# A change to a kernel

A Trainium2 kernel in raw Bass. Each change is traced through the code before it is run; then its result is given, and at the end why.

## The inputs

The reference program's inputs, by name, type and shape:

~~~text
x: float32 [8, 100, 2048]
ctx_4096: float32 [8, 722, 2048]
g_xattn: float32 [1]
g_ffn: float32 [1]
L0_ffn_qweight: int32 [2048, 1536]
L0_ffn_weight_scale: float32 [2048, 1]
L0_ffn_weight_zero_point: float32 [2048, 1]
L0_ffn_bias: float32 [2048]
~~~

## The kernel

This version passes the check below. Parts that the changes do not touch are left out, as marked.

~~~python
from contextlib import ExitStack
import concourse.bass as bass
from concourse import mybir
F32 = mybir.dt.float32
F32R = mybir.dt.float32r
F16 = mybir.dt.float16
I32 = mybir.dt.int32
U16 = mybir.dt.uint16
ALU = mybir.AluOpType
ACT = mybir.ActivationFunctionType
AX = mybir.AxisListType
EPS = 1e-5
X_SCALE = 256.0
BIAS16 = 1024 + 32
def flamingo_block(nc, x, ctx_in, g_xattn, g_ffn, qweight, wscale, wzero, wbias, out):
    B, R, D = x.shape
    K = ctx_in.shape[1]
    N, WP = qweight.shape
    P = 128
    CH = D // P
    GW = K // 2
    assert K % 2 == 0 and GW <= 512 and R <= P
    ROWS = [P, P, GW - 2 * P] * 2
    FIRST = [0, P, 2 * P, GW, GW + P, GW + 2 * P]
    NT = len(ROWS)
    NCH = D // 512
    G4 = D // 4
    LAST = B - 1
    RING = 5
    AHEAD = 3
    MW = GW + GW % 2
    NB = N // 512
    MT = -(-B * R // P)
    MROWS = [min(P, B * R - m * P) for m in range(MT)]
    RT = 4
    EARLY = (LAST * R) // P
    TAIL = MROWS[-1]
    STRIPS = P // 32
    assert TAIL <= 32 and CH % STRIPS == 0 and EARLY == MT - 2
    with ExitStack() as stack:
        def sb(name, shape, dt=F32):
            return stack.enter_context(nc.sbuf_tensor(name, shape, dt))
        def psum(name, shape):
            return stack.enter_context(nc.psum_tensor(name, shape, F32))
        def sem(name):
            return stack.enter_context(nc.semaphore(name))
        x1_dram = nc.dram_tensor("x1_scratch", (B, R, D), F32, kind="Internal").ap()
        rows_dram = nc.dram_tensor("rows_scratch", (B * R, D), F32, kind="Internal").ap()
        rs_dram = nc.dram_tensor("rs_scratch", (B * R, 1), F32, kind="Internal").ap()
        x1_rows = x1_dram.rearrange("b r d -> (b r) d")
        out_rows = out.rearrange("b r n -> (b r) n")
# ... lines 52 to 56 left out
        xa = sb("xa", [P, D])
        xres = sb("xres", [P, D])
        rows = sb("rows", [P, D])
        E = sb("E", [P, 2, GW])
        pT = sb("pT", [P, NT, R])
        ident = sb("ident", [P, P])
        ident16 = sb("ident16", [P, P], F16)
        fold = sb("fold", [P, 32])
        stats = sb("stats", [P, 2, NCH, 6])
        mr = sb("mr", [P, 2, 2])
        ln = sb("ln", [P, 2, 4])
        half = sb("half", [P, 1])
        soft = sb("soft", [P, 2, 4])
        cent = sb("cent", [P, 2])
        rsum = sb("rsum", [P, 2])
        rs_all = sb("rs_all", [P, MT])
        gates = sb("gates", [P, 2])
        tg = sb("tg", [P, 3])
        extra = raw[:, (LAST - 2) % 3, :, :]
        def region(par, t, n=1):
            return raw[:, (LAST - 1 + par) % 3, t:t + n, :].rearrange("p t d -> p (t d)")
        wraw = [region(0, k)[:, 0:WP].bitcast(I32) for k in range(2)]
        unp = [region(0, 2)[:, k * 1024:(k + 1) * 1024].bitcast(U16).rearrange("p (j g) -> p j g", j=4) for k in range(2)]
        WT = [region(0, 3, 2).bitcast(F16).rearrange("p (c n) -> p c n", c=CH),
              region(1, 2, 2).bitcast(F16).rearrange("p (c n) -> p c n", c=CH)]
        wn = [xa[:, k * 1024:(k + 1) * 1024].bitcast(F16) for k in range(2)]
        parts = E[:, :, :].rearrange("p g k -> p (g k)")[:, 0:512]
        scB, bB, cB = (extra[:, 2 + k, :] for k in range(3))
        xrow = [xa, extra[:, 5, :]]
        xT = [b.bitcast(F16).rearrange("p (h c r) -> p h c r", h=2, c=CH)
              for b in (extra[:, 0, :], extra[:, 1, :], region(0, 5), region(1, 0), region(1, 1), xres[:, :])] + [xT_tail]
        x1t = [region(1, 4)[:, k * 512:(k + 1) * 512] for k in range(4)]
        ot = [region(1, 5)[:, k * 512:(k + 1) * 512] for k in range(4)]
        S = psum("S", [P, 2, 512])
        pv = [psum(f"pv{n}", [P, 512]) for n in range(NCH)]
        T = [psum(f"T{k}", [P, 512]) for k in range(2)] + pv[0:2]
        ACC = [S[:, 0, :], S[:, 1, :]] + [b[:, :] for b in pv]
        NA = len(ACC)
# ... lines 95 to 110 left out
        s_out = [sem(f"s_out{k}") for k in range(4)]
# ... lines 112 to 116 left out
        s_free = [sem(f"s_free{k}") for k in range(4)]
        s_pad = sem("s_pad")
        s_qhi = sem("s_qhi")
        s_khi = sem("s_khi")
        s_scores = sem("s_scores")
        s_nmax = sem("s_nmax")
        s_exp = sem("s_exp")
        s_rcp = sem("s_rcp")
        s_coef = sem("s_coef")
        s_pvt = sem("s_pvt")
        s_pv = sem("s_pv")
        s_x1 = sem("s_x1")
        s_stat = [sem(f"s_stat{k}") for k in range(2)]
        s_aggr = [sem(f"s_aggr{k}") for k in range(2)]
        s_var = sem("s_var")
        s_pow = sem("s_pow")
        s_nt = sem("s_nt")
        s_rstd = [sem(f"s_rstd{k}") for k in range(2)]
        s_q = sem("s_q")
# ... lines 136 to 145 left out
        s_strips = sem("s_strips")
        s_parts = sem("s_parts")
        s_wn = sem("s_wn")
        s_wt = [sem(f"s_wt{k}") for k in range(RT)]
        s_y = sem("s_y")
        s_acc = sem("s_acc")
        s_e1 = sem("s_e1")
        s_e2 = sem("s_e2")
        s_mul = sem("s_mul")
        s_o = sem("s_o")
        FILL = {}
        fills = [0] * len(T)
        def fill(kind, i, n, first=0):
            for f in range(first, first + n):
                k = f % 4 if kind == "S" or kind == "q" and i < 2 else f % 2
                FILL[kind, i, f] = k, fills[k]
                fills[k] += 1
        fill("q", 0, 4)
        fill("S", 0, 2 * CH)
        fill("q", 1, 4)
        for i in range(B):
# ... lines 167 to 187 left out
        def bank(kind, i, f):
            return FILL[kind, i, f]
        def w_tiles_after(nb, m):
            if m == 4 and nb + 2 < NB:
                return [(nb + 2) * RT]
            if m < RT - 1 and 1 <= nb < NB - 1:
                return [(nb + 1) * RT + m + 1]
            return []
        def batches_for(m):
            return -(-min(B * R, (m + 1) * P) // R)
        block = stack.enter_context(nc.Block())
        @block.sync
        def _(sp):
            def load_ctx(b, t):
                sp.dma_start(raw[0:ROWS[t], b % 3, t, :], ctx_in[b, FIRST[t]:FIRST[t] + ROWS[t], :]).then_inc(s_raw[b % 3][t], 16)
            def piece(c):
                return slice(c * 512, (c + 1) * 512)
            for c in range(NCH):
                sp.dma_start(xa[0:R, piece(c)], x[0, :, piece(c)]).then_inc(s_xa0[c], 16)
            for g in range(2):
                for c in range(NCH):
# ... lines 209 to 212 left out
            sp.wait_ge(s_turned[k], u + 1)
            sp.dma_start(xa[0:R, :], x[1]).then_inc(s_xa1, 16)
            for k, g in enumerate((g_xattn, g_ffn)):
                sp.dma_start(gates[:, k:k + 1], g.partition_broadcast(P)).then_inc(s_gate, 16)
# ... lines 217 to 221 left out
            def used(b, t):
                if t < NT - 1:
                    sp.wait_ge(s_pvt, b * (NT - 1) + t + 1)
                else:
                    sp.wait_ge(s_pv, b * NCH + NCH)
            for b in range(3, B + 1):
                for t in range(NT):
# ... lines 229 to 231 left out
                if b == B:
                    sp.dma_start(scB, wscale.rearrange("n o -> (n o)").partition_broadcast(P)).then_inc(s_scB, 16)
                    sp.dma_start(bB, wbias.partition_broadcast(P)).then_inc(s_bB, 16)
                    sp.dma_start(cB, wzero.rearrange("n o -> (n o)").partition_broadcast(P)).then_inc(s_cB, 16)
            def load_w(n):
                if n >= 2:
                    sp.wait_ge(s_u, n - 1)
                sp.dma_start(wraw[n % 2], qweight[n * P:(n + 1) * P, :]).then_inc(s_w[n % 2], 16)
            def load_rows(m):
                if m == 0:
                    k, u = bank("q", LAST, 3)
                    sp.wait_ge(s_turned[k], u + 1)
                elif m >= 2:
                    k, u = bank("x", m - 2, 3)
                    sp.wait_ge(s_turned[k], u + 1)
                sp.wait_ge(s_rowsout, 16 * batches_for(m))
                sp.dma_start(xrow[m % 2][0:MROWS[m], :], rows_dram[m * P:m * P + MROWS[m], :]).then_inc(s_xrow[m % 2], 16)
            def load_x1(j):
                nb, m = divmod(j, MT)
                r = MROWS[m]
                if nb == 0 and m == EARLY:
                    sp.wait_ge(s_x1out, 16 * B)
                if j >= 4:
                    sp.wait_ge(s_o, j - 3)
                sp.dma_start(x1t[j % 4][0:r, :], x1_rows[m * P:m * P + r, nb * 512:(nb + 1) * 512]).then_inc(s_x1t[j % 4], 16)
            load_rows(0)
            load_rows(1)
# ... lines 259 to 270 left out
            sp.dma_start(rs_all[:, 0:EARLY], rs_dram[0:EARLY * P, :].rearrange("(m p) o -> p (m o)", p=P),
                         allow_slow_non_contiguous=True).then_inc(s_rsin[0], 16)
            sp.wait_ge(s_pv, B * NCH)
            sp.wait_ge(s_x1out, 16 * LAST)
            for j in range(4):
                load_x1(j)
            load_w(RT + 3)
            load_rows(5)
            load_rows(6)
            sp.wait_ge(s_rsout, 16 * B)
            for k in range(EARLY, MT):
                sp.dma_start(rs_all[0:MROWS[k], k:k + 1], rs_dram[k * P:k * P + MROWS[k], :],
                             allow_slow_non_contiguous=True).then_inc(s_rsin[1], 16)
            for nb in range(NB):
                for m in range(MT):
                    j = nb * MT + m
                    r = MROWS[m]
                    sp.wait_ge(s_o, j + 1)
                    sp.dma_start(out_rows[m * P:m * P + r, nb * 512:(nb + 1) * 512], ot[j % 4][0:r, :]).then_inc(s_out[j % 4], 16)
                    if j + 4 < NB * MT:
                        load_x1(j + 4)
                    if nb == 0 and m in (1, 3):
                        load_w(2 * RT + m // 2)
                    for n in w_tiles_after(nb, m):
                        if n + 2 < NB * RT:
                            load_w(n + 2)
            for k in range(4):
                sp.wait_ge(s_out[k], 16 * len(range(k, NB * MT, 4)))
        @block.gpsimd
        def _(pool):
            pool.memset(ident[:, :], 0.0).then_inc(s_id0, 1)
            pool.memset(ident16[:, :], 0.0).then_inc(s_id0, 1)
            pool.memset(half[:, :], -0.5).then_inc(s_half, 1)
            pool.wait_ge(s_id0, 2)
# ... lines 305 to 313 left out
            done = [0]
            def rstd(k, b):
                q = done[0]
                done[0] += 1
                vt, y0, a, c = (ln[0:R, k, i:i + 1] for i in range(4))
                to = X_SCALE if k else 1.0
                pool.wait_ge(s_aggr[k], b + 1)
                pool.tensor_scalar(vt, mr[0:R, k, 1:2], EPS, None, ALU.add).then_inc(s_var, 1)
                pool.wait_ge(s_var, q + 1)
                pool.tensor_tensor(y0, vt, half[0:R, :], ALU.pow).then_inc(s_pow, 1)
                pool.wait_ge(s_pow, q + 1)
                pool.tensor_tensor(a, y0, y0, ALU.mult).then_inc(s_nt, 1)
                pool.wait_ge(s_nt, q * 3 + 1)
                pool.tensor_tensor(a, a, vt, ALU.mult).then_inc(s_nt, 1)
                pool.wait_ge(s_nt, q * 3 + 2)
                pool.tensor_scalar(c, a, -0.5 * to, 1.5 * to, ALU.mult, ALU.add).then_inc(s_nt, 1)
                pool.wait_ge(s_nt, q * 3 + 3)
                pool.tensor_tensor(mr[0:R, k, 1:2], y0, c, ALU.mult).then_inc(s_rstd[k], 1)
            def next_x(b):
                f = bank("q", b - 1, 3)
                pool.wait_ge(s_turned[f[0]], f[1] + 1)
                pool.dma_start(xa[0:R, :], x[b]).then_inc(s_xa, 16)
            def x1_out(i):
                pool.wait_ge(s_x1, i * NCH + NCH)
                pool.dma_start(x1_dram[i], xres[0:R, :]).then_inc(s_x1out, 16)
            def rs_out(i):
                pool.wait_ge(s_rs, i + 1)
                if i == LAST:
                    pool.wait_ge(s_rsout, 16 * LAST)
                pool.dma_start(rs_dram[i * R:(i + 1) * R, :], rsum[0:R, i % 2:i % 2 + 1]).then_inc(s_rsout, 16)
            def rows_out(i):
                pool.wait_ge(s_rows, i + 1)
                pool.dma_start(rows_dram[i * R:(i + 1) * R, :], rows[0:R, :]).then_inc(s_rowsout, 16)
            def next_xres(i):
                pool.wait_ge(s_x1out, 16 * i)
                pool.wait_ge(s_mid, i)
                pool.dma_start(xres[0:R, :], x[i]).then_inc(s_xres, 16)
# ... lines 351 to 369 left out
        def _(act):
            def copied(kind, i, f, dst, src, **how):
                k, u = bank(kind, i, f)
                act.wait_ge(s_turned[k], u + 1)
                act.activation(dst, src(T[k]), ACT.Copy, **how).then_inc(s_free[k], 1)
            def queries(b):
                for f in range(4):
                    k, u = bank("q", b, f)
                    act.wait_ge(s_turned[k], u + 1)
                    act.activation(qT[:, 0, 4 * f:4 * f + 4, :], T[k][:, 0:4 * R].rearrange("p (c r) -> p c r", r=R),
                                   ACT.Copy).then_inc(s_qhi, 1)
            def context(b):
                for f in range(2 * CH):
                    k, u = bank("S", b, f)
                    act.wait_ge(s_turned[k], u + 1)
                    act.activation(khi[:, (b * 2 * CH + f) % RING, 0:GW], T[k][:, 0:GW], ACT.Copy).then_inc(s_khi, 1)
            def exps(b):
                if b >= 1:
                    k, u = bank("P", b - 1, 1)
                    act.wait_ge(s_turned[k], u + 1)
                act.wait_ge(s_nmax, b + 1)
                act.activation(E[0:R, :, :], S[0:R, :, 0:GW], ACT.Exp, bias=soft[0:R, b % 2, 0:1],
                               accum_out=soft[0:R, b % 2, 1:2]).then_inc(s_exp, 1)
            def probs(b):
                for f in range(2):
                    k, u = bank("P", b, f)
                    act.wait_ge(s_turned[k], u + 1)
                    act.activation(pT[:, 3 * f:3 * f + 2, :], T[k][:, 0:2 * R].rearrange("p (t r) -> p t r", r=R), ACT.Copy)
                    act.activation(pT[0:ROWS[2], 3 * f + 2, :], T[k][0:ROWS[2], 2 * R:3 * R], ACT.Copy).then_inc(s_free[k], 1)
            def rows_hi(m, half):
                if m == 5:
                    act.wait_ge(s_x1out, 16 * B)
                r = MROWS[m]
                for f in (2 * half, 2 * half + 1):
                    k, u = bank("x", m, f)
                    act.wait_ge(s_turned[k], u + 1)
                    act.activation(xT[m][:, 0, 4 * f:4 * f + 4, :], T[k][:, :].rearrange("p (c r) -> p c r", r=r),
                                   ACT.Copy).then_inc(s_hi, 1)
            def tail_hi():
                k, u = bank("x", MT - 1, 0)
                act.wait_ge(s_turned[k], u + 1)
                act.activation(xT[MT - 1][:, 0, :, :], T[k][:, :].rearrange("p (c r) -> p c r", r=TAIL), ACT.Copy).then_inc(s_hi, 1)
            def weights(n):
                nb, rt = divmod(n, RT)
                for f in range(2):
                    copied("W", n, f, WT[nb % 2][:, 8 * f:8 * f + 8, rt * P:(rt + 1) * P],
                           lambda t: t[:, :].bitcast(F16).rearrange("p (c n) -> p c n", n=P), bias=-float(BIAS16))
            def weights_exact(n):
                if n >= 2 * RT + 2:
                    act.wait_ge(s_wt[(n - 2) % RT], 16 * ((n - 2) // RT - 1))
                act.wait_ge(s_u, n + 1)
                act.activation(wn[n % 2], unp[n % 2].rearrange("p j g -> p (j g)").bitcast(F16), ACT.Copy,
                               bias=-float(BIAS16)).then_inc(s_wn, 1)
            def weights_turned(n):
                nb, rt = divmod(n, RT)
                act.wait_ge(s_y, (nb - 1) * MT)
                act.wait_ge(s_wn, n - 2 * RT + 1)
                act.dma_start_transpose(WT[nb % 2][:, :, rt * P:(rt + 1) * P], wn[n % 2]).then_inc(s_wt[rt], 16)
            def strips(nb):
                if nb >= 1:
                    act.wait_ge(s_y, nb * MT)
                act.wait_ge(s_strips, nb + 1)
                act.activation(parts, ACC[(nb * MT + MT - 1) % NA][:, :], ACT.Copy).then_inc(s_parts, 1)
            queries(0)
            context(0)
            queries(1)
            exps(0)
            act.wait_ge(s_gate, 32)
            act.activation(tg[:, 0:2], gates[:, :], ACT.Tanh).then_inc(s_tanh, 1)
            for i in range(B):
                if i < LAST:
# ... lines 441 to 477 left out
        @block.vector
        def _(dve):
            def stats_piece(k, b, src, c):
                dve.bn_stats(stats[0:R, k, c, :], src[0:R, c * 512:(c + 1) * 512]).then_inc(s_stat[k], 1)
            def mean_and_variance(k, b):
                dve.wait_ge(s_stat[k], b * NCH + NCH)
                dve.bn_aggr(mr[0:R, k, :], stats[0:R, k, :, :].rearrange("p a b -> p (a b)")).then_inc(s_aggr[k], 1)
            def ln1_stats(b, pieces=range(NCH)):
                for c in pieces:
                    if b == 0:
                        dve.wait_ge(s_xa0[c], 16)
                    elif b == 1 and c == 0:
                        dve.wait_ge(s_xa1, 16)
                    elif c == 0:
                        dve.wait_ge(s_xa, 16 * (b - 1))
                    stats_piece(0, b, xa, c)
                    if c == NCH - 1:
                        mean_and_variance(0, b)
            def ln1_norm(b):
                dve.wait_ge(s_rstd[0], b + 1)
                pieces = [xa[0:R, c * 512:(c + 1) * 512] for c in range(NCH)] if b == 0 else [xa[0:R, :]]
                for p in pieces:
                    dve.tensor_scalar(p, p, mr[0:R, 0, 0:1], mr[0:R, 0, 1:2], ALU.subtract, ALU.mult).then_inc(s_q, 1)
            def row_max(b):
                dve.wait_ge(s_scores, b + 1)
                dve.tensor_reduce(soft[0:R, b % 2, 0:1], S[0:R, :, 0:GW], AX.XY, ALU.max, negate=True).then_inc(s_nmax, 1)
            def coef(b):
                dve.wait_ge(s_exp, b + 1)
                dve.reciprocal(soft[0:R, b % 2, 2:3], soft[0:R, b % 2, 1:2]).then_inc(s_rcp, 1)
                if b == 0:
                    dve.wait_ge(s_tanh, 1)
                dve.wait_ge(s_rcp, b + 1)
                dve.tensor_scalar(soft[0:R, b % 2, 3:4], soft[0:R, b % 2, 2:3], tg[0:R, 0:1], None, ALU.mult).then_inc(s_coef, 1)
            def residual(i):
                if i == 0:
                    dve.wait_ge(s_xres0, 16)
                else:
                    dve.wait_ge(s_xres, 16 * i)
                dve.wait_ge(s_coef, i + 1)
                for n in range(NCH):
                    dve.wait_ge(s_pv, i * NCH + n + 1)
                    piece = xres[0:R, n * 512:(n + 1) * 512]
                    dve.scalar_tensor_tensor(out=piece, in0=pv[n][0:R, :], scalar=soft[0:R, i % 2, 3:4], in1=piece,
                                             op0=ALU.mult, op1=ALU.add).then_inc(s_x1, 1)
            def ln2_stats(i):
                dve.wait_ge(s_x1, i * NCH + NCH)
                for c in range(NCH):
                    stats_piece(1, i, xres, c)
                mean_and_variance(1, i)
            def ln2_center(i):
                if i >= 1:
                    dve.wait_ge(s_rowsout, 16 * i)
                dve.wait_ge(s_aggr[1], i + 1)
                dve.tensor_scalar(rows[0:R, :], xres[0:R, :], mr[0:R, 1, 0:1], None, ALU.subtract, ALU.add,
                                  accum_out=cent[0:R, i % 2:i % 2 + 1]).then_inc(s_mid, 1)
            def ln2_scale(i):
                dve.wait_ge(s_mid, i + 1)
                dve.wait_ge(s_rstd[1], i + 1)
                dve.tensor_scalar(rows[0:R, :], rows[0:R, :], mr[0:R, 1, 1:2], None, ALU.mult).then_inc(s_rows, 1)
                if i >= 2:
                    dve.wait_ge(s_rsout, 16 * (i - 1))
                dve.tensor_scalar(rsum[0:R, i % 2:i % 2 + 1], cent[0:R, i % 2:i % 2 + 1], mr[0:R, 1, 1:2], -1.0, ALU.mult,
                                  ALU.mult).then_inc(s_rs, 1)
            def rows_lo(m, half):
                r = MROWS[m]
                for f in (2 * half, 2 * half + 1):
                    k, u = bank("x", m, f)
                    dve.wait_ge(s_hi, 4 * m + f + 1)
                    hi, lo = (xT[m][:, h, 4 * f:4 * f + 4, :] for h in range(2))
                    dve.tensor_tensor(lo, T[k][:, :].rearrange("p (c r) -> p c r", r=r), hi, ALU.subtract).then_inc(s_free[k], 1)
            def tail_lo():
                k, u = bank("x", MT - 1, 0)
                dve.wait_ge(s_hi, 4 * (MT - 1) + 1)
                hi, lo = (xT[MT - 1][:, h, :, :] for h in range(2))
                dve.tensor_tensor(lo, T[k][:, :].rearrange("p (c r) -> p c r", r=TAIL), hi, ALU.subtract).then_inc(s_free[k], 1)
            def unpack(n):
                dve.wait_ge(s_w[n % 2], 16 * (n // 2) + 16)
# ... lines 555 to 566 left out
                dve.wait_ge(s_u1, n + 1)
                dve.tensor_scalar(unp[n % 2][:, 1, :], unp[n % 2][:, 1, :], 0x6400, None, ALU.bitwise_or).then_inc(s_u, 1)
            def scale_and_bias():
                dve.wait_ge(s_scB, 16)
                dve.tensor_scalar(scB, scB, tg[:, 2:3], None, ALU.mult).then_inc(s_k, 1)
                dve.wait_ge(s_bB, 16)
                dve.tensor_scalar(bB, bB, tg[:, 1:2], None, ALU.mult).then_inc(s_consts, 1)
            def shares():
                dve.wait_ge(s_cB, 16)
                dve.wait_ge(s_k, 1)
                dve.scalar_tensor_tensor(out=cB, in0=cB, scalar=32.0, in1=scB, op0=ALU.subtract, op1=ALU.mult).then_inc(s_consts, 1)
            def before(j):
                nb, m = divmod(j, MT)
                r, cols, t = MROWS[m], slice(nb * 512, (nb + 1) * 512), x1t[j % 4]
                if j == 0:
                    dve.wait_ge(s_consts, 2)
                    dve.wait_ge(s_rsin[0], 16)
                if nb == 0 and m == EARLY:
                    dve.wait_ge(s_rsin[1], 16 * (MT - EARLY))
                dve.wait_ge(s_x1t[j % 4], 16 * (j // 4) + 16)
                dve.scalar_tensor_tensor(out=t[0:r, :], in0=cB[0:r, cols], scalar=rs_all[0:r, m:m + 1], in1=t[0:r, :],
                                         op0=ALU.mult, op1=ALU.add).then_inc(s_e1, 1)
                dve.wait_ge(s_e1, j + 1)
                dve.tensor_tensor(t[0:r, :], t[0:r, :], bB[0:r, cols], ALU.add).then_inc(s_e2, 1)
            def after(j):
                nb, m = divmod(j, MT)
                r, cols, o = MROWS[m], slice(nb * 512, (nb + 1) * 512), ot[j % 4]
                if j >= 4:
                    dve.wait_ge(s_out[j % 4], 16 * (j // 4))
                dve.wait_ge(s_y, j + 1)
                dve.tensor_tensor(o[0:r, :], ACC[j % NA][0:r, :], scB[0:r, cols], ALU.mult).then_inc(s_mul, 1)
                dve.wait_ge(s_mul, j + 1)
                dve.wait_ge(s_e2, j + 1)
                dve.tensor_tensor(o[0:r, :], o[0:r, :], x1t[j % 4][0:r, :], ALU.add).then_inc(s_o, 1)
            def queries_lo(b):
                for f in range(4):
                    k, u = bank("q", b, f)
                    dve.wait_ge(s_qhi, 4 * b + f + 1)
                    dve.tensor_tensor(qT[:, 1, 4 * f:4 * f + 4, :], T[k][:, 0:4 * R].rearrange("p (c r) -> p c r", r=R),
                                      qT[:, 0, 4 * f:4 * f + 4, :].bitcast(F32), ALU.subtract).then_inc(s_free[k], 1)
            def context_lo(b, between):
                for f in range(2 * CH):
                    if f in between:
                        between[f]()
                    k, u = bank("S", b, f)
                    slot = (b * 2 * CH + f) % RING
                    dve.wait_ge(s_khi, b * 2 * CH + f + 1)
                    dve.tensor_tensor(klo[:, slot, 0:GW], T[k][:, 0:GW], khi[:, slot, 0:GW].bitcast(F32),
                                      ALU.subtract).then_inc(s_free[k], 1)
            def first_coef():
                coef(0)
                dve.tensor_scalar(tg[:, 2:3], tg[:, 1:2], 1.0 / X_SCALE, None, ALU.mult).then_inc(s_tg, 1)
                dve.wait_ge(s_tg, 1)
            dve.memset(khi[:, :, GW:MW].bitcast(F32), 0.0).then_inc(s_pad, 1)
            dve.memset(klo[:, :, GW:MW].bitcast(F32), 0.0).then_inc(s_pad, 1)
            ln1_stats(0)
            ln1_norm(0)
            queries_lo(0)
            context_lo(0, {21: lambda: ln1_stats(1, (0,)), 23: lambda: ln1_stats(1, (1,)), 25: lambda: ln1_stats(1, (2,)),
                           27: lambda: ln1_stats(1, (3,))})
            ln1_norm(1)
            queries_lo(1)
            row_max(0)
# ... lines 630 to 697 left out
        def _(pe):
            def turn(kind, i, f, blocks):
                k, u = bank(kind, i, f)
                if u >= 1:
                    pe.wait_ge(s_free[k], u)
                for dst, src, n in blocks:
                    last = pe.transpose(dst(T[k]), src, ident[0:n, 0:n])
                last.then_inc(s_turned[k], 1)
            def written(kind, i, f):
                k, u = bank(kind, i, f)
                pe.wait_ge(s_free[k], u + 1)
            def at(j, width, r=P):
                return lambda t: t[0:r, j * width:(j + 1) * width]
            def queries(b, fills=range(4)):
                for f in fills:
                    if b == 0:
                        pe.wait_ge(s_q, f + 1)
                    elif f == 0:
                        pe.wait_ge(s_q, b + NCH)
                    turn("q", b, f, [(at(j, R), xa[0:R, (4 * f + j) * P:(4 * f + j + 1) * P], R) for j in range(4)])
            def scores(b, between={}):
                for f in range(2 * CH + AHEAD):
                    if f in between:
                        between[f]()
                    if f < 2 * CH:
# ... lines 723 to 725 left out
                        elif b > 0 and c == 0:
                            for t in range(3):
                                pe.wait_ge(s_raw[b % 3][3 * g + t], 16 * (b // 3) + (16 if b % 3 else 0))
                        if b >= 2 and f in (2, 3):
                            pe.wait_ge(s_x1, (b - 2) * NCH + f - 1)
                        turn("S", b, f, [(lambda s, t=t: s[:, t * P:t * P + ROWS[t]],
                                          raw[0:ROWS[t], b % 3, 3 * g + t, c * P:(c + 1) * P], ROWS[t]) for t in range(3)])
                    if f >= AHEAD:
# ... lines 734 to 736 left out
                        if e == 0:
                            if b >= 1:
                                pe.wait_ge(s_exp, b)
                            for d in range(2, 4):
                                written("q", b, d)
                        pe.wait_ge(s_khi, b * 2 * CH + e + 1)
                        for h in range(2):
                            pe.matmul(S[0:R, g, 0:MW], qT[:, h, c, :], khi[:, slot, :], start=(c == 0 and h == 0), stop=False)
                        written("S", b, e)
                        last = pe.matmul(S[0:R, g, 0:MW], qT[:, 0, c, :], klo[:, slot, :], start=False, stop=(c == CH - 1))
                last.then_inc(s_scores, 1)
            def probs(b):
                pe.wait_ge(s_exp, b + 1)
                for f in range(2):
                    turn("P", b, f, [(at(t, R, ROWS[t]), E[0:R, f, t * P:t * P + ROWS[t]], R) for t in range(3)])
            def attend(b, between={}):
                for t in range(NT):
                    if t in between:
# ... lines 755 to 757 left out
                    for n in range(NCH):
                        if t == 0 and b >= 1:
                            pe.wait_ge(s_x1, (b - 1) * NCH + n + 1)
                        last = pe.matmul(pv[n][0:R, :], pT[0:ROWS[t], t, :], raw[0:ROWS[t], b % 3, t, n * 512:(n + 1) * 512],
                                         start=(t == 0), stop=(t == NT - 1))
                        if t == NT - 1:
                            last.then_inc(s_pv, 1)
                    if t < NT - 1:
                        last.then_inc(s_pvt, 1)
            def normed(m, fills):
                r = MROWS[m]
                if 0 in fills:
                    pe.wait_ge(s_xrow[m % 2], 16 * (m // 2) + 16)
                for f in fills:
                    n = 512 // r
                    turn("x", m, f, [(at(j, r), xrow[m % 2][0:r, 4 * gb * P + q:4 * (gb + 1) * P:4], r)
                                     for j in range(n) for q, gb in [divmod(n * f + j, G4 // P)]])
            def weights(n):
                pe.wait_ge(s_u, n + 1)
                for f in range(2):
                    k, u = bank("W", n, f)
                    pe.wait_ge(s_free[k], u)
                    for c in range(8 * f, 8 * f + 8):
                        q, gb = divmod(c, G4 // P)
                        last = pe.transpose(T[k][:, :].bitcast(F16)[:, (c % 8) * P:(c % 8 + 1) * P],
                                            unp[n % 2][:, q, gb * P:(gb + 1) * P].bitcast(F16), ident16[:, :])
                    last.then_inc(s_turned[k], 1)
            def multiply(nb, m, between={}):
                j = nb * MT + m
                r = MROWS[m]
                if m == 0:
                    for f in range(2):
                        if nb < 2:
                            written("W", nb * RT + RT - 1, f)
                    if nb >= 2:
                        for k in range(RT):
                            pe.wait_ge(s_wt[k], 16 * (nb - 1))
                if nb == 0:
                    for f in (2, 3):
                        written("x", m, f)
                if j < 2:
                    pe.wait_ge(s_exp, B)
                elif j < NA:
                    pe.wait_ge(s_x1, LAST * NCH + j - 1)
                else:
                    pe.wait_ge(s_mul, j - NA + 1)
                for c in range(CH):
                    if c in between:
                        between[c]()
                    for h in range(2):
                        last = pe.matmul(ACC[j % NA][0:r, :], xT[m][:, h, c, :], WT[nb % 2][:, c, :],
                                         start=(c == 0 and h == 0), stop=(c == CH - 1 and h == 1))
                last.then_inc(s_y, 1)
            def multiply_tail(nb):
                j = nb * MT + MT - 1
                if nb == 0:
                    written("x", MT - 1, 0)
                pe.wait_ge(s_mul, j - NA + 1)
                for c in range(0, CH, STRIPS):
                    for h in range(2):
                        for k in range(STRIPS):
                            last = pe.matmul(ACC[j % NA][32 * k:32 * k + TAIL, :], xT[MT - 1][:, h, c + k, :],
                                             WT[nb % 2][:, c + k, :], start=(c == 0 and h == 0),
                                             stop=(c == CH - STRIPS and h == 1), tile_position=(0, 32 * k))
                last.then_inc(s_strips, 1)
            def add_strips(nb):
                j = nb * MT + MT - 1
                pe.wait_ge(s_parts, nb + 1)
                pe.matmul(ACC[j % NA][0:TAIL, :], fold[:, 0:TAIL], parts, start=True, stop=True).then_inc(s_y, 1)
            pe.wait_ge(s_id, 2)
            pe.wait_ge(s_fold, 1 + STRIPS)
            pe.wait_ge(s_pad, 2)
            queries(0)
            scores(0)
            queries(1)
            for i in range(LAST):
                scores(i + 1, {2 * CH: lambda: probs(i)})
                if i + 2 < B:
                    attend(i, {4: lambda: queries(i + 2, (0, 1)), 5: lambda: queries(i + 2, (2, 3))})
# ... lines 837 to 840 left out
            attend(LAST, {1: lambda: weights(1), 2: lambda: normed(2, (0, 1)), 3: lambda: normed(2, (2, 3)),
                          4: lambda: weights(2), 5: lambda: weights(3)})
            multiply(0, 0, {8: lambda: weights(RT)})
            multiply(0, 1, {5: lambda: normed(3, (0, 1)), 11: lambda: normed(3, (2, 3))})
            multiply(0, 2, {3: lambda: normed(4, (0, 1)), 7: lambda: weights(RT + 1), 11: lambda: normed(4, (2, 3))})
            multiply(0, 3, {8: lambda: weights(RT + 2)})
            multiply(0, 4, {3: lambda: normed(5, (0, 1)), 8: lambda: normed(5, (2, 3)), 13: lambda: normed(6, (0,))})
            multiply_tail(0)
            multiply(0, 5, {8: lambda: weights(RT + 3)})
            add_strips(0)
            for nb in range(1, NB):
                for m in range(MT):
                    if m == MT - 2:
                        multiply_tail(nb)
                    if m < MT - 1:
                        multiply(nb, m)
                    else:
                        add_strips(nb)
_INS = ["x", "ctx_4096", "g_xattn", "g_ffn", "L0_ffn_qweight", "L0_ffn_weight_scale", "L0_ffn_weight_zero_point", "L0_ffn_bias"]
def kernel(**inputs):
    import numpy as np
    import concourse.bacc as bacc
    from concourse.bass_utils import run_bass_kernel_spmd
    nc = bacc.Bacc("TRN2", target_bir_lowering=False, num_devices=1)
    arrays, args = {}, []
    for name in _INS:
        a = np.ascontiguousarray(inputs[name])
        arrays[f"in_{name}"] = a
        args.append(nc.dram_tensor(f"in_{name}", a.shape, mybir.dt.from_np(a.dtype), kind="ExternalInput").ap())
    shape = np.asarray(inputs["x"]).shape
    args.append(nc.dram_tensor("out_y", shape, F32, kind="ExternalOutput").ap())
    flamingo_block(nc, *args)
    r = run_bass_kernel_spmd(nc, [arrays], core_ids=[0])
    return r.results[0]["out_y"]
~~~

## The check

Each version is built for the chip and then run in the instruction-level simulator with its race detector on. The run must end, and the outputs must be finite and agree with the reference within bounds. A version can fail by a data race, a semaphore race, a deadlock, NaN or inf, wrong values, a read of memory that it has not written, or a refusal by the build. The simulator fills memory that was never written with NaN and refuses most reads of bytes that still belong to an earlier tile.

## Change 1, to the kernel above

~~~diff
--- before.py
+++ after.py
@@ -71,6 +71,7 @@
         rsum = sb("rsum", [P, 2])
         rs_all = sb("rs_all", [P, MT])
         gates = sb("gates", [P, 2])
+        scale0 = sb("scale0", [P, 1])
         tg = sb("tg", [P, 3])
         extra = raw[:, (LAST - 2) % 3, :, :]
         def region(par, t, n=1):
@@ -120,6 +121,7 @@
         s_khi = sem("s_khi")
         s_scores = sem("s_scores")
         s_nmax = sem("s_nmax")
+        s_max0 = sem("s_max0")
         s_exp = sem("s_exp")
         s_rcp = sem("s_rcp")
         s_coef = sem("s_coef")
@@ -153,6 +155,7 @@
         s_e2 = sem("s_e2")
         s_mul = sem("s_mul")
         s_o = sem("s_o")
+        s_last = sem("s_last")
         FILL = {}
         fills = [0] * len(T)
         def fill(kind, i, n, first=0):
@@ -193,6 +196,9 @@
             if m < RT - 1 and 1 <= nb < NB - 1:
                 return [(nb + 1) * RT + m + 1]
             return []
+        def tile(j):
+            nb, p = divmod(j, MT)
+            return nb, p if nb < NB - 1 or p < MT - 2 else 2 * MT - 3 - p
         def batches_for(m):
             return -(-min(B * R, (m + 1) * P) // R)
         block = stack.enter_context(nc.Block())
@@ -247,7 +253,7 @@
                 sp.wait_ge(s_rowsout, 16 * batches_for(m))
                 sp.dma_start(xrow[m % 2][0:MROWS[m], :], rows_dram[m * P:m * P + MROWS[m], :]).then_inc(s_xrow[m % 2], 16)
             def load_x1(j):
-                nb, m = divmod(j, MT)
+                nb, m = tile(j)
                 r = MROWS[m]
                 if nb == 0 and m == EARLY:
                     sp.wait_ge(s_x1out, 16 * B)
@@ -281,9 +287,8 @@
             for k in range(EARLY, MT):
                 sp.dma_start(rs_all[0:MROWS[k], k:k + 1], rs_dram[k * P:k * P + MROWS[k], :],
                              allow_slow_non_contiguous=True).then_inc(s_rsin[1], 16)
-            for nb in range(NB):
-                for m in range(MT):
-                    j = nb * MT + m
+            for j in range(NB * MT - 1):
+                    nb, m = tile(j)
                     r = MROWS[m]
                     sp.wait_ge(s_o, j + 1)
                     sp.dma_start(out_rows[m * P:m * P + r, nb * 512:(nb + 1) * 512], ot[j % 4][0:r, :]).then_inc(s_out[j % 4], 16)
@@ -294,8 +299,15 @@
                     for n in w_tiles_after(nb, m):
                         if n + 2 < NB * RT:
                             load_w(n + 2)
+            j = NB * MT - 1
+            nb, m = tile(j)
+            for h in range(2):
+                sp.wait_ge(s_o, j + 1 + h)
+                sp.dma_start(out_rows[m * P:m * P + MROWS[m], nb * 512 + 256 * h:nb * 512 + 256 * h + 256],
+                             ot[j % 4][0:MROWS[m], 256 * h:256 * h + 256]).then_inc(s_last, 16)
             for k in range(4):
-                sp.wait_ge(s_out[k], 16 * len(range(k, NB * MT, 4)))
+                sp.wait_ge(s_out[k], 16 * len(range(k, NB * MT - 1, 4)))
+            sp.wait_ge(s_last, 32)
         @block.gpsimd
         def _(pool):
             pool.memset(ident[:, :], 0.0).then_inc(s_id0, 1)
@@ -317,6 +329,7 @@
                 done[0] += 1
                 vt, y0, a, c = (ln[0:R, k, i:i + 1] for i in range(4))
                 to = X_SCALE if k else 1.0
+                dst = mr[0:R, k, 1:2] if (k, b) != (0, 0) else scale0[0:R, :]
                 pool.wait_ge(s_aggr[k], b + 1)
                 pool.tensor_scalar(vt, mr[0:R, k, 1:2], EPS, None, ALU.add).then_inc(s_var, 1)
                 pool.wait_ge(s_var, q + 1)
@@ -328,7 +341,7 @@
                 pool.wait_ge(s_nt, q * 3 + 2)
                 pool.tensor_scalar(c, a, -0.5 * to, 1.5 * to, ALU.mult, ALU.add).then_inc(s_nt, 1)
                 pool.wait_ge(s_nt, q * 3 + 3)
-                pool.tensor_tensor(mr[0:R, k, 1:2], y0, c, ALU.mult).then_inc(s_rstd[k], 1)
+                pool.tensor_tensor(dst, y0, c, ALU.mult).then_inc(s_rstd[k], 1)
             def next_x(b):
                 f = bank("q", b - 1, 3)
                 pool.wait_ge(s_turned[f[0]], f[1] + 1)
@@ -389,7 +402,7 @@
                     act.wait_ge(s_turned[k], u + 1)
                 act.wait_ge(s_nmax, b + 1)
                 act.activation(E[0:R, :, :], S[0:R, :, 0:GW], ACT.Exp, bias=soft[0:R, b % 2, 0:1],
-                               accum_out=soft[0:R, b % 2, 1:2]).then_inc(s_exp, 1)
+                               scale=1.0 if b else scale0[0:R, :], accum_out=soft[0:R, b % 2, 1:2]).then_inc(s_exp, 1)
             def probs(b):
                 for f in range(2):
                     k, u = bank("P", b, f)
@@ -429,7 +442,8 @@
                 if nb >= 1:
                     act.wait_ge(s_y, nb * MT)
                 act.wait_ge(s_strips, nb + 1)
-                act.activation(parts, ACC[(nb * MT + MT - 1) % NA][:, :], ACT.Copy).then_inc(s_parts, 1)
+                j = nb * MT + MT - 1 - (nb == NB - 1)
+                act.activation(parts, ACC[j % NA][:, :], ACT.Copy).then_inc(s_parts, 1)
             queries(0)
             context(0)
             queries(1)
@@ -481,6 +495,8 @@
                 dve.bn_stats(stats[0:R, k, c, :], src[0:R, c * 512:(c + 1) * 512]).then_inc(s_stat[k], 1)
             def mean_and_variance(k, b):
                 dve.wait_ge(s_stat[k], b * NCH + NCH)
+                if (k, b) == (0, 1):
+                    dve.wait_ge(s_rstd[0], 1)
                 dve.bn_aggr(mr[0:R, k, :], stats[0:R, k, :, :].rearrange("p a b -> p (a b)")).then_inc(s_aggr[k], 1)
             def ln1_stats(b, pieces=range(NCH)):
                 for c in pieces:
@@ -493,14 +509,21 @@
                     stats_piece(0, b, xa, c)
                     if c == NCH - 1:
                         mean_and_variance(0, b)
+            def centred():
+                dve.wait_ge(s_aggr[0], 1)
+                for p in [xa[0:R, c * 512:(c + 1) * 512] for c in range(NCH)]:
+                    dve.tensor_scalar(p, p, mr[0:R, 0, 0:1], None, ALU.subtract).then_inc(s_q, 1)
             def ln1_norm(b):
                 dve.wait_ge(s_rstd[0], b + 1)
-                pieces = [xa[0:R, c * 512:(c + 1) * 512] for c in range(NCH)] if b == 0 else [xa[0:R, :]]
-                for p in pieces:
-                    dve.tensor_scalar(p, p, mr[0:R, 0, 0:1], mr[0:R, 0, 1:2], ALU.subtract, ALU.mult).then_inc(s_q, 1)
+                dve.tensor_scalar(xa[0:R, :], xa[0:R, :], mr[0:R, 0, 0:1], mr[0:R, 0, 1:2], ALU.subtract, ALU.mult).then_inc(s_q, 1)
             def row_max(b):
                 dve.wait_ge(s_scores, b + 1)
-                dve.tensor_reduce(soft[0:R, b % 2, 0:1], S[0:R, :, 0:GW], AX.XY, ALU.max, negate=True).then_inc(s_nmax, 1)
+                nmax = soft[0:R, b % 2, 0:1]
+                dve.tensor_reduce(nmax, S[0:R, :, 0:GW], AX.XY, ALU.max, negate=True).then_inc(s_nmax if b else s_max0, 1)
+                if b == 0:
+                    dve.wait_ge(s_max0, 1)
+                    dve.wait_ge(s_rstd[0], 1)
+                    dve.tensor_scalar(nmax, nmax, scale0[0:R, :], None, ALU.mult).then_inc(s_nmax, 1)
             def coef(b):
                 dve.wait_ge(s_exp, b + 1)
                 dve.reciprocal(soft[0:R, b % 2, 2:3], soft[0:R, b % 2, 1:2]).then_inc(s_rcp, 1)
@@ -576,7 +599,7 @@
                 dve.wait_ge(s_k, 1)
                 dve.scalar_tensor_tensor(out=cB, in0=cB, scalar=32.0, in1=scB, op0=ALU.subtract, op1=ALU.mult).then_inc(s_consts, 1)
             def before(j):
-                nb, m = divmod(j, MT)
+                nb, m = tile(j)
                 r, cols, t = MROWS[m], slice(nb * 512, (nb + 1) * 512), x1t[j % 4]
                 if j == 0:
                     dve.wait_ge(s_consts, 2)
@@ -589,15 +612,19 @@
                 dve.wait_ge(s_e1, j + 1)
                 dve.tensor_tensor(t[0:r, :], t[0:r, :], bB[0:r, cols], ALU.add).then_inc(s_e2, 1)
             def after(j):
-                nb, m = divmod(j, MT)
-                r, cols, o = MROWS[m], slice(nb * 512, (nb + 1) * 512), ot[j % 4]
+                nb, m = tile(j)
+                r, o = MROWS[m], ot[j % 4]
                 if j >= 4:
                     dve.wait_ge(s_out[j % 4], 16 * (j // 4))
-                dve.wait_ge(s_y, j + 1)
-                dve.tensor_tensor(o[0:r, :], ACC[j % NA][0:r, :], scB[0:r, cols], ALU.mult).then_inc(s_mul, 1)
-                dve.wait_ge(s_mul, j + 1)
-                dve.wait_ge(s_e2, j + 1)
-                dve.tensor_tensor(o[0:r, :], o[0:r, :], x1t[j % 4][0:r, :], ALU.add).then_inc(s_o, 1)
+                halves = 2 if j == NB * MT - 1 else 1
+                w = 512 // halves
+                for h in range(halves):
+                    part, cols = slice(h * w, (h + 1) * w), slice(nb * 512 + h * w, nb * 512 + (h + 1) * w)
+                    dve.wait_ge(s_y, j + 1 + h)
+                    dve.tensor_tensor(o[0:r, part], ACC[j % NA][0:r, part], scB[0:r, cols], ALU.mult).then_inc(s_mul, 1)
+                    dve.wait_ge(s_mul, j + 1 + h)
+                    dve.wait_ge(s_e2, j + 1)
+                    dve.tensor_tensor(o[0:r, part], o[0:r, part], x1t[j % 4][0:r, part], ALU.add).then_inc(s_o, 1)
             def queries_lo(b):
                 for f in range(4):
                     k, u = bank("q", b, f)
@@ -620,7 +647,7 @@
             dve.memset(khi[:, :, GW:MW].bitcast(F32), 0.0).then_inc(s_pad, 1)
             dve.memset(klo[:, :, GW:MW].bitcast(F32), 0.0).then_inc(s_pad, 1)
             ln1_stats(0)
-            ln1_norm(0)
+            centred()
             queries_lo(0)
             context_lo(0, {21: lambda: ln1_stats(1, (0,)), 23: lambda: ln1_stats(1, (1,)), 25: lambda: ln1_stats(1, (2,)),
                            27: lambda: ln1_stats(1, (3,))})
@@ -783,7 +810,7 @@
                                             unp[n % 2][:, q, gb * P:(gb + 1) * P].bitcast(F16), ident16[:, :])
                     last.then_inc(s_turned[k], 1)
             def multiply(nb, m, between={}):
-                j = nb * MT + m
+                j = nb * MT + m + (nb == NB - 1 and m == MT - 2)
                 r = MROWS[m]
                 if m == 0:
                     for f in range(2):
@@ -801,15 +828,18 @@
                     pe.wait_ge(s_x1, LAST * NCH + j - 1)
                 else:
                     pe.wait_ge(s_mul, j - NA + 1)
-                for c in range(CH):
-                    if c in between:
-                        between[c]()
-                    for h in range(2):
-                        last = pe.matmul(ACC[j % NA][0:r, :], xT[m][:, h, c, :], WT[nb % 2][:, c, :],
-                                         start=(c == 0 and h == 0), stop=(c == CH - 1 and h == 1))
-                last.then_inc(s_y, 1)
+                pieces = 2 if j == NB * MT - 1 else 1
+                w = 512 // pieces
+                for cols in (slice(k * w, (k + 1) * w) for k in range(pieces)):
+                    for c in range(CH):
+                        if c in between:
+                            between[c]()
+                        for h in range(2):
+                            last = pe.matmul(ACC[j % NA][0:r, cols], xT[m][:, h, c, :], WT[nb % 2][:, c, cols],
+                                             start=(c == 0 and h == 0), stop=(c == CH - 1 and h == 1))
+                    last.then_inc(s_y, 1)
             def multiply_tail(nb):
-                j = nb * MT + MT - 1
+                j = nb * MT + MT - 1 - (nb == NB - 1)
                 if nb == 0:
                     written("x", MT - 1, 0)
                 pe.wait_ge(s_mul, j - NA + 1)
@@ -821,7 +851,7 @@
                                              stop=(c == CH - STRIPS and h == 1), tile_position=(0, 32 * k))
                 last.then_inc(s_strips, 1)
             def add_strips(nb):
-                j = nb * MT + MT - 1
+                j = nb * MT + MT - 1 - (nb == NB - 1)
                 pe.wait_ge(s_parts, nb + 1)
                 pe.matmul(ACC[j % NA][0:TAIL, :], fold[:, 0:TAIL], parts, start=True, stop=True).then_inc(s_y, 1)
             pe.wait_ge(s_id, 2)
@@ -849,13 +879,14 @@
             multiply(0, 5, {8: lambda: weights(RT + 3)})
             add_strips(0)
             for nb in range(1, NB):
-                for m in range(MT):
-                    if m == MT - 2:
+                for m in range(MT - 1):
+                    if m == MT - 2 - (nb == NB - 1):
                         multiply_tail(nb)
-                    if m < MT - 1:
-                        multiply(nb, m)
-                    else:
+                    if m == MT - 2 and nb == NB - 1:
                         add_strips(nb)
+                    multiply(nb, m)
+                if nb < NB - 1:
+                    add_strips(nb)
 _INS = ["x", "ctx_4096", "g_xattn", "g_ffn", "L0_ffn_qweight", "L0_ffn_weight_scale", "L0_ffn_weight_zero_point", "L0_ffn_bias"]
 def kernel(**inputs):
     import numpy as np
~~~

### Trace

1. The hunks in order:
   - `scale0` [P,1] in SBUF; semaphores `s_max0` and `s_last`; helper `tile(j)`.
   - SP: `load_x1` and the output loop use `tile`; the last tile is stored in two halves on `s_last`.
   - Pool: `rstd(0,0)` writes `scale0` instead of `mr[...,0,1]`.
   - ACT: `exps` takes `scale=`; `strips` shifts `j` in the last column block.
   - DVE: a guard before `bn_aggr` (0,1); `centred`; `ln1_norm` without pieces; `row_max(0)` multiplies by `scale0`; `before` and `after` use `tile`, and `after` has halves for the last `j`.
   - PE: `multiply`, `multiply_tail` and `add_strips` have new `j`; two column pieces for the last `j`; reordered final loop.

2. Sizes. `xT` has six buffers plus the tail, and `normed(6, (0,))` is the tail, so MT = 7. `queries` uses 4 fills of 4 blocks, so CH = 16, D = 2048, NCH = 4 and NA = 6. The output has the shape of `x` and the residual is added by column, so N = 2048 and NB = 4. NB * MT = 28 output tiles. `scale0` adds 4 bytes of data per partition, and two semaphores are added; the totals cannot be formed from the printed lines.

3. Is `tile` consistent? For j = 0..20 it is `divmod`. For j = 21..25, p = 0..4 gives m = p. For j = 26, p = 5 gives 2*7-3-5 = 6 (tail). For j = 27, p = 6 gives m = 5. PE: `multiply(3,5)` has j = 21+5+1 = 27, and `multiply_tail(3)`, `add_strips(3)` and `strips(3)` have j = 26. All engines name ACC[2] for the tail and ACC[3] for the last tile. Rows r are TAIL at 26 and 128 at 27. Consistent.

4. PE order in nb = 3: multiplies m = 0..3, then at m = 4 `multiply_tail`, `multiply(3,4)`, then `add_strips`, `multiply(3,5)`. `s_y` is 21 before, 22..25 after m = 0..3, 26 after m = 4, 27 after the strips are added, 28 and 29 after the two pieces. `after(26)` waits for 27, and `after(27)` for 28 and 29. For nb = 1, 2 the tail is still issued before m = 5 and the strips added after it.

5. Can the early tail block or reuse a live bank? It waits `s_mul` >= 26-6+1 = 21, which `after(20)` supplies from `s_y` = 21, already issued. ACT `strips(3)` waits `s_y` >= 21, so the previous `parts` has been read by `add_strips(2)`, and `s_strips` >= 4. PE meanwhile writes ACC[1]; ACT reads ACC[2]. No cycle here, and no shared bank.

6. SP counts. The loop covers j = 0..26; `load_x1(j+4)` reaches 27 at j = 23. `w_tiles_after(3, m)` is empty for every m, so the swap moves no weight load. `s_out[3]` receives j = 3,7,...,23, six DMAs, 96; `after(27)` waits 16*6 = 96. The final wait uses `range(3, 27, 4)`, also six. `s_last` has two DMAs and one wait for the full 32, so partial counts cannot satisfy it. `s_o` is 28 then 29. The first store reads columns 0..255 of `ot[3]` while DVE writes 256..511: disjoint bytes.

7. Batch 0 normalisation. `centred` waits `s_aggr[0]` >= 1, then increments `s_q` four times; PE waits f+1, and later `b + NCH` = 5, which `ln1_norm(1)` supplies with its single increment. The queries lack rstd, but the scores are linear in them. `row_max(0)` makes -max, waits `s_max0`, waits `s_rstd[0]`, multiplies by `scale0`, then increments `s_nmax`. Exp computes scale0*S - scale0*max, which is correct as rstd is positive. The Trainium skill's ScalarE page allows a per-partition pointer as scale.

8. Does anything read or overwrite `mr` wrongly? Pool reads variance (0,0) into `vt`; `bn_aggr` for (0,1) overwrites it only after `s_rstd[0]` >= 1, which follows that read on Pool. The mean read by `centred` is by DVE, and DVE knows it complete ahead of that `bn_aggr` through `s_q`, PE's `queries(0)` and ACT's `s_qhi`, for which `queries_lo(0)` waits; `ln1_norm(0)` used to read it from the same place. For b >= 1 `rstd` still writes `mr`. `scale0` is written before `s_rstd[0]` = 1 and read by DVE behind that wait and by ACT behind `s_nmax`. No uninitialised read and no loss of order.

9. The two column pieces. Shapes are legal: f16 operands, 256 output columns within one bank. `WT[1][:, c, cols]` is right for piece 0 and piece 1, and `scB` uses nb*512+h*w. `between` is empty, so its callbacks are not repeated. The second piece's `start=True` clears bits over the bank but not data, and the first group is already complete, so its sums stand.

10. Who touches ACC[3] between `s_y` = 28 and 29? PE: the last matmul of piece 0 does `last.then_inc(s_y, 1)`, and the generator continues at once with piece 1, 32 matmuls into `ACC[27 % 6][0:128, 256:512]`; no wait stands between them. DVE: `dve.wait_ge(s_y, j + 1 + h)` with h = 0 is `s_y >= 28`, then `tensor_tensor(o[0:r, part], ACC[j % NA][0:r, part], ...)` reads columns 0..255. ACC[3] is `pv[1]`, one [P,512] fp32 tensor, exactly one 2 KiB bank. Both pieces are in it, on all four quadrants.

11. Could some other wait keep them apart? PE's only earlier wait for this tile is `s_mul >= 22`. DVE's remaining wait before the read is `s_out[3]` >= 96, for an early store. Nothing makes PE wait for `s_mul` = 28, nor DVE for `s_y` = 29 at h = 0. Disjoint columns do not help: the Trainium skill's PSUM page says that a TensorE write and a VectorE read of the same bank and quadrant collide even at disjoint columns, are not arbitrated, and must be guarded by bank. Piece 1 streams 32 x 256 columns, so the read normally falls inside it. Elsewhere on the printed paths a bank is handed over whole, as with `s_free`, `s_mul` and `s_scores`.

12. Weighing. Counts, tile order, scaling and final stores close. The unordered PE write and DVE read of bank `pv[1]` in the last tile is a real fault that the schedule invites, with nothing earlier found failing. Left-out DVE and ACT driver lines only order the calls and cannot separate the two pieces on PE. The forecast is a PSUM bank conflict, with doubt only over whether the check counts disjoint columns of one bank.

Verdict before the run: it fails with a data race (chance of passing: 17 in 100).

### Result

The version failed with a data race.

~~~text
PsumBankConflict: PSUM bank conflict (core 0): DVE READ(pv1) and the earlier PE WRITE(pv1) both use PSUM bank 3, partitions 0-31, and nothing orders them: the earlier instruction is PE instruction #3064 and engine DVE is only synchronized with PE instructions through #3044.
Prior Instruction I-6956 :  PE Matmult out=[dt.float32@pv1_set+256:[[512, 128], [1, 256]]] in=[dt.float16@raw_set+37632:[[73728, 128], [1, 256]], dt.float16@xres_set+3200:[[4096, 128], [1, 128]]] start_tensor_calc=False stop_tensor_calc=False tile_size=(128, 128) tile_position=(0, 0) 
Current Instruction I-2806 : DVE TensorTensor wait:S[s_y]>=28 out=[dt.float32@raw_set+24064:[[36864, 128], [1, 256]]] in=[dt.float32@pv1_set:[[512, 128], [1, 256]], dt.float32@raw_set+30208:[[36864, 128], [1, 256]]] op=AluOpType.mult  update:S[s_mul]++1
~~~

## Trying a fix

Steps 10 and 11 found this. I-2806 is the DVE multiply of `after(27)`, h = 0, behind `s_y` >= 28, reading `pv1` columns 0..255; I-6956 is a piece 1 matmul at `pv1_set+256`. Both use bank 3, and DVE is synchronized only through PE #3044, not #3064.

~~~diff
--- before.py
+++ after.py
@@ -622,5 +622,5 @@
                     part, cols = slice(h * w, (h + 1) * w), slice(nb * 512 + h * w, nb * 512 + (h + 1) * w)
                     dve.wait_ge(s_y, j + 1 + h)
-                    dve.tensor_tensor(o[0:r, part], ACC[j % NA][0:r, part], scB[0:r, cols], ALU.mult).then_inc(s_mul, 1)
+                    dve.tensor_tensor(o[0:r, part], ACC[(j + h) % NA][0:r, part], scB[0:r, cols], ALU.mult).then_inc(s_mul, 1)
                     dve.wait_ge(s_mul, j + 1 + h)
                     dve.wait_ge(s_e2, j + 1)
@@ -831,10 +831,13 @@
                 pieces = 2 if j == NB * MT - 1 else 1
                 w = 512 // pieces
-                for cols in (slice(k * w, (k + 1) * w) for k in range(pieces)):
+                for k in range(pieces):
+                    cols = slice(k * w, (k + 1) * w)
+                    if k:
+                        pe.wait_ge(s_mul, j + k - NA + 1)
                     for c in range(CH):
                         if c in between:
                             between[c]()
                         for h in range(2):
-                            last = pe.matmul(ACC[j % NA][0:r, cols], xT[m][:, h, c, :], WT[nb % 2][:, c, cols],
+                            last = pe.matmul(ACC[(j + k) % NA][0:r, cols], xT[m][:, h, c, :], WT[nb % 2][:, c, cols],
                                              start=(c == 0 and h == 0), stop=(c == CH - 1 and h == 1))
                     last.then_inc(s_y, 1)
~~~

Piece 1 moves to `ACC[28 % 6]`, which is `pv[2]`, last used by tile 22. Its new wait `s_mul` >= 23 follows `after(22)`, whose `s_y` >= 23 is already issued, so no cycle arises. DVE reads each half from its own bank, and every count and tile size stays. Earlier tiles keep their banks. What remains is a fault after this point or in the values, such as the scaling of batch 0, which the stopped run never compared. Chance of passing: 92 in 100.

The patched version passed the check.

The pass confirms that the patch cures the fault: the pieces lie in separate banks, each guarded against its last reader. It keeps the overlap of the DVE read with piece 1 and adds one PE wait, which protects the sums of tile 22. The values, the batch 0 scaling included, agree within bounds in the simulator; the patched version was not run on a chip. No other printed place needs the same mend.

## Why change 1 failed

The deciding rule is that of the Trainium skill's PSUM page: a TensorE write and a VectorE read must be ordered by bank and quadrant, not by address. The kernel before the change kept to it with one `s_y` increment per tile, after the tile's last matmul, so the bank passed to DVE whole.

A chip would be exposed too: an overlap raises `PSUM_COLLISION` (status 1004) and the colliding read mostly returns wrong data. Not run.

The trace in hindsight. The verdict was right, and steps 10 and 11 decided it. The doubt left in step 12, whether the check counts disjoint columns of one bank, is settled: it does. The patched version passed with the tile order, the store halves and the `scale0` path unchanged, so the closings of steps 3 to 8 stand for the simulator. Step 2 noted that the memory totals need unprinted lines and rested nothing on them. Step 5 and the patch's wait for `s_mul` >= 23 take it that DVE calls `after` in the order of j; the DVE lines that make those calls are left out, so this order is not shown by the printed code.

To carry over. When a change splits one accumulated output tile into column pieces so that another engine can read the first piece early, check that the pieces lie in different PSUM banks or that the matmuls of the next piece wait for the read, and that the wait before each piece covers the last reader of its own bank.
